# Expert tile count no longer rounded up to whole rounds of four, with the loops, index prefetch and final waits of every engine adjusted

A Trainium2 kernel in raw Bass, reviewed for correctness before it was run.

## The reference

~~~python
import numpy as np
import jax
import jax.numpy as jnp
def _softmax(x, axis=-1):
    return jax.nn.softmax(x, axis=axis)
def _gelu(x):
    return jax.nn.gelu(x, approximate=True)
def _silu(x):
    return jax.nn.silu(x)
def _sigmoid(x):
    return jax.nn.sigmoid(x)
def _layernorm(x, axis=-1, eps=1e-05):
    m = jnp.mean(x, axis=axis, keepdims=True)
    v = jnp.var(x, axis=axis, keepdims=True)
    return (x - m) / jnp.sqrt(v + eps)
def _scatter_add(tgt, idx, src, axis=0):
    return tgt.at[idx].add(src)
def _segment_sum(src, seg, n):
    return jax.ops.segment_sum(src, seg, n)
kernel_name = 'mk_adaln_ffn_d1_seqx_r8_032b1b'
def setup_inputs(seed: int=0):
    np.random.seed(seed)
    _w = jnp.asarray
    def _rec_inputs():
        import jax
        import jax.numpy as jnp
        _rk = jax.random.key(seed)
        x = -8.015e-05 + 0.9999 * jax.random.normal(jax.random.fold_in(_rk, 1), (64, 32, 256), jnp.float32)
        _lenS = 32 - jax.random.randint(jax.random.fold_in(_rk, 7), (64,), 0, max(1, 32 // 4) + 1, jnp.int32)
        _lenS2 = 32 - jax.random.randint(jax.random.fold_in(_rk, 8), (64,), 0, max(1, 32 // 4) + 1, jnp.int32)
        cond_1024 = 0.00191187 + 0.999416 * jax.random.normal(jax.random.fold_in(_rk, 11), (64, 128), jnp.float32)
        return (x, cond_1024)
    x, cond_1024 = _rec_inputs()
    def _L0_cond_setup():
        import jax, jax.numpy as jnp
        import numpy as np
        B, N, V_DIM, Q_DIM = (32, 100, 256, 128)
        key = jax.random.key(seed)
        k1, k2, k3, k4 = jax.random.split(key, 4)
        v = jax.random.normal(k1, (B, N, V_DIM), dtype=jnp.float32)
        q = jax.random.normal(k2, (B, Q_DIM), dtype=jnp.float32)
        W3 = jax.random.normal(k3, (Q_DIM, V_DIM), dtype=jnp.float32) * (1.0 / np.sqrt(Q_DIM))
        b3 = jnp.zeros((V_DIM,), dtype=jnp.float32)
        W2 = jax.random.normal(k4, (V_DIM, V_DIM), dtype=jnp.float32) * (1.0 / np.sqrt(V_DIM))
        b2 = jnp.zeros((V_DIM,), dtype=jnp.float32)
        return {'v': v, 'q': q, 'W3': W3, 'b3': b3, 'W2': W2, 'b2': b2}
    _L0_cond_all = _L0_cond_setup()
    _L0_cond_in = {k: v for k, v in _L0_cond_all.items() if k in ('W3', 'b3', 'W2', 'b2')}
    del _L0_cond_all
    def _L0_ffn_setup():
        import jax, jax.numpy as jnp
        import numpy as np
        from jax import lax
        H = 256
        I = 176
        E = 16
        TOP_K = 6
        IS = 2 * I
        def _swiglu(x, w13_, w2_):
            gu = x @ w13_.T
            g, u = jnp.split(gu, 2, axis=-1)
            return jax.nn.silu(g) * u @ w2_.T
        key = jax.random.key(seed)
        ks = jax.random.split(key, 6)
        return {'hidden_states': jax.random.normal(ks[0], (1, 256, H), jnp.float32), 'gate_w': jax.random.normal(ks[1], (E, H), jnp.float32) * 0.02, 'w13': jax.random.normal(ks[2], (E, 2 * I, H), jnp.float32) * 0.02, 'w2': jax.random.normal(ks[3], (E, H, I), jnp.float32) * 0.02, 'sw13': jax.random.normal(ks[4], (2 * IS, H), jnp.float32) * 0.02, 'sw2': jax.random.normal(ks[5], (H, IS), jnp.float32) * 0.02}
    _L0_ffn_all = _L0_ffn_setup()
    _L0_ffn_in = {k: v for k, v in _L0_ffn_all.items() if k in ('gate_w', 'w13', 'w2', 'sw13', 'sw2')}
    del _L0_ffn_all
    return {'x': x, 'cond_1024': cond_1024, 'L0_cond_W3': _L0_cond_in['W3'], 'L0_cond_b3': _L0_cond_in['b3'], 'L0_cond_W2': _L0_cond_in['W2'], 'L0_cond_b2': _L0_cond_in['b2'], 'L0_ffn_gate_w': _L0_ffn_in['gate_w'], 'L0_ffn_w13': _L0_ffn_in['w13'], 'L0_ffn_w2': _L0_ffn_in['w2'], 'L0_ffn_sw13': _L0_ffn_in['sw13'], 'L0_ffn_sw2': _L0_ffn_in['sw2']}
def reference(x, cond_1024, L0_cond_W3, L0_cond_b3, L0_cond_W2, L0_cond_b2, L0_ffn_gate_w, L0_ffn_w13, L0_ffn_w2, L0_ffn_sw13, L0_ffn_sw2):
    import jax
    import jax.numpy as jnp
    def _L0_cond_ref(v, q, W3, b3, W2, b2):
        import jax, jax.numpy as jnp
        import numpy as np
        B, N, V_DIM, Q_DIM = (32, 100, 256, 128)
        q_emb = jax.nn.relu(q @ W3 + b3)
        n = v.shape[1]
        v_sum = jnp.sum(v, axis=1, keepdims=True)
        x = (n * v + v_sum) * q_emb[:, None, :]
        return jax.nn.relu(x @ W2 + b2)
    def _L0_ffn_ref(hidden_states, gate_w, w13, w2, sw13, sw2):
        import jax, jax.numpy as jnp
        import numpy as np
        from jax import lax
        H = 256
        I = 176
        E = 16
        TOP_K = 6
        IS = 2 * I
        def _swiglu(x, w13_, w2_):
            gu = x @ w13_.T
            g, u = jnp.split(gu, 2, axis=-1)
            return jax.nn.silu(g) * u @ w2_.T
        B, S, Hd = hidden_states.shape
        x = hidden_states.reshape(-1, Hd)
        T = x.shape[0]
        scores = jax.nn.softmax(x @ gate_w.T, axis=-1)
        topk_w, topk_ids = lax.top_k(scores, TOP_K)
        topk_w = topk_w / (topk_w.sum(-1, keepdims=True) + 1e-20)
        combine = jnp.einsum('tk,tke->te', topk_w, jax.nn.one_hot(topk_ids, E, dtype=topk_w.dtype))
        def body(acc, ew):
            w13_e, w2_e, c_e = ew
            y = _swiglu(x, w13_e, w2_e)
            return (acc + c_e[:, None] * y, None)
        out, _ = lax.scan(body, jnp.zeros_like(x), (w13, w2, combine.T))
        out = out + _swiglu(x, sw13, sw2)
        return out.reshape(B, S, Hd)
    x = x + _L0_ffn_ref(_L0_cond_ref(x, cond_1024, L0_cond_W3, L0_cond_b3, L0_cond_W2, L0_cond_b2), L0_ffn_gate_w, L0_ffn_w13, L0_ffn_w2, L0_ffn_sw13, L0_ffn_sw2)
    return x
_drawn_inputs = setup_inputs
def setup_inputs(seed=0):
    import zlib
    import numpy as np
    out = dict(_drawn_inputs(seed))
    spreads = {'L0_cond_b3': (0.0, 0.1), 'L0_cond_b2': (0.0, 0.8)}
    factors = {}
    for name, (base, spread) in spreads.items():
        noise = np.random.default_rng([zlib.crc32(name.encode()), seed]).standard_normal(out[name].shape)
        drawn = base * np.exp(spread * noise) if base else spread * noise
        out[name] = jnp.asarray(drawn.astype(out[name].dtype))
    for name, factor in factors.items():
        out[name] = (out[name] * factor).astype(out[name].dtype)
    return out
~~~

## The kernel before

This version passed the check below.

Parts that the change does not touch are left out, as marked.

~~~python
from contextlib import ExitStack
import concourse.bass as bass
from concourse import mybir
from concourse.alu_op_type import AluOpType as ALU
P = 128
F32 = mybir.dt.float32
F32R = mybir.dt.float32r
BF16 = mybir.dt.bfloat16
F16 = mybir.dt.float16
I32 = mybir.dt.int32
U32 = mybir.dt.uint32
ACT = mybir.ActivationFunctionType
AX = mybir.AxisListType
RING = 4
LAG = 6
AHEAD = 3
def reuse(eng, sem, value):
    if not (isinstance(value, int) and value <= 0):
        eng.wait_ge(sem, value)
def adaln_moe_ffn(nc, x_rows, xT, qT, w3, b3, w2c, b2, gateT, w13T, w2T, sw13T, sw2T,
                  ident, tri, ones, iota_e, iota_k, iota_p, token1, out, top_k):
    T, H = x_rows.shape
    KC = H // P
    B = qT.shape[1]
    N = T // B
    E = gateT.shape[2]
    I2 = w13T.shape[3]
    I = I2 // 2
    IC = I // KC
    SJ = sw2T.shape[1]
    GT = 512
    NG = T // GT
    BG = GT // N
    TG = GT // P
    TT = T // P
    TK = TT * top_k
    NT = -(-(TK + E - 1) // RING) * RING
    EARLY = NG // 2
    W = H + 2 * top_k
    assert NT <= P
    hid_dram = nc.dram_tensor("hid_rows", (T, W), F32, kind="Internal").ap()
    sums = [nc.dram_tensor(f"sum{i}", (T + P, H), F32, kind="Internal").ap() for i in range(2)]
    late_dram = nc.dram_tensor("late_hid", (NG - EARLY, P, KC, GT), F32, kind="Internal").ap()
    with ExitStack() as ctx:
        def sb(name, shape, dt=F32):
            return ctx.enter_context(nc.sbuf_tensor(name, shape, dt))
        def sem(name):
            return ctx.enter_context(nc.semaphore(name))
        w13_hi = sb("w13_hi", [P, E, KC, I2], F32R)
        w13_lo = sb("w13_lo", [P, E, KC, I2], F32R)
        w2_hi = sb("w2_hi", [IC, E, KC, H], F32R)
        w2_lo = sb("w2_lo", [IC, E, KC, H], F32R)
        SW13, SW2 = KC * 2 * SJ * P, SJ * H
        def shared_weights(a):
            return (a[:, 0:SW13].rearrange("p (k v n) -> p k v n", k=KC, v=2),
                    a[:, SW13:SW13 + SW2].rearrange("p (j n) -> p j n", j=SJ))
        with nc.sbuf_tensor("x_gathered", [P, RING, W], F32) as xg:
            pass
        act_rest = sb("act_lo", [P, RING, W], F32R)
        x_hi = sb("x_hi", [P, 2, KC * P], F32R)
        x_lo = sb("x_lo", [P, 2, KC * P], F32R)
        sil_h = sb("silu_and_h", [P, 4, I])
        sil, hid_e = sil_h[:, 0:2], sil_h[:, 2:4]
        a_hi = sb("a_hi", [IC, 2, KC * P], F32R)
        a_lo = sb("a_lo", [IC, 2, KC * P], F32R)
        y_sb = sb("y_sb", [P, RING, H])
        gidx = sb("gather_index", [P, RING], U32)
        sidx = sb("scatter_index", [P, RING], U32)
        EL = 2
        SEL = TK * E
        R_END = GT * KC + SEL
        front_words = R_END + EARLY * KC * GT + TG * H + P * top_k + NT * top_k
        HL, SWN = (NG - EARLY) * KC * GT, SW13 + SW2
        assert 2 * HL + SWN <= front_words
        with nc.sbuf_tensor("arena", [P, front_words], F32) as arena, nc.sbuf_tensor("sw", [P, SWN], F32) as sw:
# ... lines 76 to 85 left out
        LATE_X = E - -(-(NG - 2) * KC * GT // (KC * I2))
# ... lines 87 to 101 left out
        OHL, OHH = P * top_k // 2, NT * top_k // 2
# ... lines 103 to 107 left out
        SPLIT = 256
# ... lines 109 to 111 left out
        def late_groups(a):
            return a.rearrange("p (g k n) -> p g k n", g=NG - EARLY, k=KC)
        hid_l = late_groups(hid_raw)
        hid_hi_lo = late_groups(hid_h), late_groups(late[:, 0:HL])
        sw_hi, sw_lo = shared_weights(sw_h), shared_weights(sw_rest)
        free = w13_hi[:, :, :, :].rearrange("p e k n -> p (e k n)").bitcast(F32)
        group_sums = [free[:, n * TG * H:(n + 1) * TG * H].rearrange("p (t n) -> p t n", t=TG) for n in range(NG + 2)]
        sum_a, sum_b = group_sums[:NG], group_sums[NG:]
        act_l, act_lo = (a[:, :, :].rearrange("p r n -> p (r n)")[:, 0:2 * GT].rearrange("p (b n) -> p b n", b=2)
                         for a in (xg, act_rest))
        act_hi = [x_hi[:, :, :].rearrange("p b n -> p (b n)"), late[:, 2 * HL + SWN:2 * HL + SWN + GT]]
        assert 2 * KC * P == GT and 2 * HL + SWN + GT <= front_words
        def r_words(a, n):
            return oh[1][:, a:a + n]
        TE = TT * E
        shifted = r_words(0, TE).rearrange("p (t e) -> p t e", e=E)
        expd = r_words(TE, TE).rearrange("p (t e) -> p t e", e=E)
        score = r_words(2 * TE, TE).rearrange("p (t e) -> p t e", e=E)
        slot_te = r_words(0, TE).rearrange("p (t e) -> p t e", e=E)
        top = r_words(3 * TE, TT * 8).rearrange("p (t k) -> p t k", k=8)
        topi = r_words(3 * TE + TT * 8, TT * 8).bitcast(U32).rearrange("p (t k) -> p t k", k=8)
        w_tok = sb("w_tok", [P, TT, 2, top_k])
        rsmall = sb("rsmall", [P, 3, TT])
        slot = sb("slot", [P, TK])
        slot_i = r_words(TE, 2 * TK).bitcast(I32).rearrange("p (v n) -> p v n", v=2)
        slot_lo = sb("slot_lo", [P, TK], F16)
        slot_hi = sb("slot_hi", [P, TK], F16)
        mask = sb("mask", [P, TT + 1, E], BF16)
        esm = sb("esm", [P, 6, E])
        esi = sb("esi", [P, 2, E], I32)
        te_p = sb("te_p", [P, 1])
        te_diag = sb("te_diag", [P, P], BF16)
        te_all = sb("te_all", [P, NT])
        te = sb("te", [1, NT + 2 * RING], I32)
        idx_f = r_words(TE, NT)
        idx_t = r_words(2 * TE, NT)
        g_all = sb("g_all", [P, NT], U32)
        s_all = sb("s_all", [P, NT], U32)
        w_pick = sb("w_pick", [P, RING, top_k])
        w_slot = sb("w_slot", [P, RING])
        past_end = sb("past_end", [P, 1])
        ident_sb = sb("ident_sb", [P, P])
        tri_sb = sb("tri_sb", [P, P], BF16)
        ones_sb = sb("ones_sb", [P, P], BF16)
        iota_e_sb = sb("iota_e_sb", [P, E])
        iota_p_sb = sb("iota_p_sb", [P, 1])
        token1_sb = sb("token1_sb", [P, TT])
        q_sb = sb("q_sb", [P, B])
        w3_sb = sil_h[:, 0:2].rearrange("p a n -> p (a n)")[:, 0:H]
        vsum = sil_h[:, 2:4].rearrange("p a n -> p (a n)")[:, 0:2 * KC * BG].rearrange("p (b k n) -> p b k n", b=2, k=KC)
        qemb = sb("qemb", [P, KC, B])
        b3_sb = sb("b3_sb", [P, KC])
        b2_sb = sb("b2_sb", [P, KC])
        gate_sb = sb("gate_sb", [P, KC, E])
        zeros_h = sb("zeros_h", [P, P], F16)
        assert OHL + 2 * OHH + H <= SEL
        zero_row = sel[:, SEL - H:]
        gu_x = ctx.enter_context(nc.psum_tensor("gu_x", [P, 4, GT], F32))
        h_y = ctx.enter_context(nc.psum_tensor("h_y", [P, 4, GT], F32))
        ps_gu, ps_x = [gu_x[:, 0], gu_x[:, 1]], [gu_x[:, 2], gu_x[:, 3]]
        ps_h, ps_y = [h_y[:, 0], h_y[:, 1]], [h_y[:, 2], h_y[:, 3]]
        ps_rank, ps_logit, ps_idx = ps_h[0], ps_h[1], ps_h[1]
        s_q = sem("q_loaded")
        s_w2c = sem("w2c_loaded")
        s_c1 = sem("b2_gate_loaded")
        s_c2 = sem("constants_loaded")
        s_sw = sem("shared_weights_loaded")
# ... lines 179 to 214 left out
        s_base = sem("base_ready")
        s_basest = sem("base_stored")
        s_gi = sem("gather_index_ready")
        s_xgin = [sem(f"x_gathered{i}") for i in range(RING)]
        s_t1 = sem("x_transposed")
        s_xhi = sem("x_hi_ready")
        s_xlo = sem("x_lo_ready")
        s_gu = sem("gate_up_in_psum")
        s_sil = sem("silu_ready")
        s_h = sem("h_ready")
        s_t2 = sem("h_transposed")
        s_ahi = sem("a_hi_ready")
        s_alo = sem("a_lo_ready")
        s_yps = sem("y_in_psum")
        s_yout = sem("y_ready")
        s_scat = [sem(f"y_scattered{i}") for i in range(RING)]
        s_carry = sem("carries_a_wait")
        s_hl = sem("late_hid_loaded")
        s_lhi = sem("late_operands_hi")
        s_llo = sem("late_operands_lo")
        s_acthi = sem("act_hi_ready")
        s_actlo = sem("act_lo_ready")
        s_suma = [sem(f"sum_loaded{g}") for g in range(NG)]
        s_add = sem("sums_added")
        s_done = sem("late_half_done")
        s_out = sem("out_stored")
        block = ctx.enter_context(nc.Block())
        def steps(eng, body, last, begin=None):
            rounds = range(-(-last // RING))
            for q in rounds[:1]:
                args = (begin(q),) if begin else ()
                for r in range(RING):
                    body(q * RING + r, r, q, *args)
            with eng.Fori(1, NT // RING) as q:
                args = (begin(q),) if begin else ()
                for r in range(RING):
                    body(q * RING + r, r, q, *args)
            for q in rounds[NT // RING:]:
                args = (begin(q),) if begin else ()
                for r in range(last - q * RING):
                    body(q * RING + r, r, q, *args)
        SPLIT_AT = 2
        def rounds_with_splits(eng, body, last, split):
            first = SPLIT_AT
            for src, hi, lo, n in splits:
                with eng.Fori(first, first + n) as q:
                    split(src, hi, lo, q - first, q - SPLIT_AT)
                    for r in range(RING):
                        body(q * RING + r, r, q)
                first += n
            with eng.Fori(first, last) as q:
                for r in range(RING):
                    body(q * RING + r, r, q)
        def live(t):
            return not isinstance(t, int) or 0 <= t < NT
        assert EARLY == 2 and SJ == 3 and TT == 16
        def pair(body, q):
            for b in range(2):
                body(2 * q + b, b)
        PIECES = [(e, part) for e in range(E) for part in range(2)]
        def split_piece(w13, w2, n):
            e, part = PIECES[n]
            return w13[:, e] if part == 0 else w2[:, e]
        SUM_ORDER = list(range(EARLY, NG)) + list(range(EARLY))
        @block.sync
        def _(sp):
            sp.dma_start(x_g[0][:, 0], xT[:, 0, 0:GT]).then_inc(s_x0[0], 16)
            sp.dma_start(w3_sb, w3).then_inc(s_q, 16)
            sp.dma_start(q_sb[:, :], qT).then_inc(s_q, 16)
            sp.dma_start(b3_sb[:, :], b3).then_inc(s_q, 16)
            sp.dma_start(w2c_sb, w2c).then_inc(s_w2c, 16)
# ... lines 286 to 297 left out
            for dst, src in ((ident_sb, ident), (tri_sb, tri), (ones_sb, ones), (iota_e_sb, iota_e),
                             (iota_p_sb, iota_p), (token1_sb, token1)):
                sp.dma_start(dst[:, :], src).then_inc(s_c2, 16)
            sp.dma_start(iota_k_sb, iota_k).then_inc(s_c2, 16)
            for i in range(1, E // EL):
                if i > 2:
                    sp.wait_ge(s_whi, 2 * EL * (i - 2))
                load_weights(i)
                if i == 3:
                    sp.dma_start(sw13, sw13T).then_inc(s_sw, 16)
                    sp.dma_start(sw2, sw2T).then_inc(s_sw, 16)
            def rows_of(dram, g):
                return dram[g * GT:(g + 1) * GT, :].rearrange("(t p) n -> p t n", p=P)
            sp.dma_start(sums[0][T:T + P, :], x_rows[0:P, :]).then_inc(s_sum0, 16)
            sp.dma_start(sums[1][T:T + P, :], x_rows[0:P, :]).then_inc(s_sum0, 16)
            for g in range(NG):
                sp.dma_start(sums[0][g * GT:(g + 1) * GT, :], x_rows[g * GT:(g + 1) * GT, :]).then_inc(s_sum0, 16)
            sp.wait_ge(s_w, 1)
            sp.dma_start(hid_dram[:, H:W].rearrange("(t p) k -> p t k", p=P),
                         w_tok[:, :, :, :].rearrange("p t a k -> p t (a k)")).then_inc(s_wst, 16)
            sp.wait_ge(s_zero, 3)
            for g in range(EARLY, NG):
                sp.dma_start(rows_of(sums[1], g), zero_row.unsqueeze(1).to_broadcast([P, TG, H])).then_inc(s_sum0, 16)
            for g in range(EARLY):
                sp.wait_ge(s_base, (g + 1) * 2)
                sp.dma_start(rows_of(sums[1], g), base[g]).then_inc(s_basest, 16)
            sp.wait_ge(s_basest, 16 * EARLY)
            sp.wait_ge(s_late, 16 * (NG - EARLY))
            sp.wait_ge(s_sum0, 16 * (2 + NG + NG - EARLY))
            sp.wait_ge(s_yout, LAG + 1)
            for g in range(NG - EARLY):
                sp.dma_start(hid_l[:, g], late_dram[g]).then_inc(s_hl, 16)
            for r in range(RING):
                sp.wait_ge(s_scat[r], 16 * (NT // RING))
            for n, g in enumerate(SUM_ORDER):
                if n >= 2:
                    sp.wait_ge(s_add, n - 1)
                sp.dma_start(sum_a[g], rows_of(sums[0], g)).then_inc(s_suma[g], 16)
                sp.dma_start(sum_b[n % 2], rows_of(sums[1], g)).then_inc(s_suma[g], 16)
            for n, g in enumerate(SUM_ORDER):
                if g < EARLY:
                    sp.wait_ge(s_add, n + 1)
                    sp.dma_start(rows_of(out, g), sum_a[g]).then_inc(s_out, 16)
            for g in range(EARLY, NG):
                for b in range(2):
                    sp.wait_ge(s_done, 2 * (g - EARLY) + b + 1)
                    at_t = g * GT + b * GT // 2
                    sp.dma_start(out[at_t:at_t + GT // 2, :].rearrange("(t p) n -> p t n", p=P),
                                 sum_a[g][:, 2 * b:2 * b + 2, :]).then_inc(s_out, 16)
            sp.wait_ge(s_out, 16 * (EARLY + 2 * (NG - EARLY)))
        @block.gpsimd
        def _(pool):
            for n in range(len(PIECES)):
                pool.wait_ge(s_whi, n + 1)
                lo = split_piece(w13_lo, w2_lo, n)
                nc.gpsimd.tensor_sub(lo, lo.bitcast(F32), split_piece(w13_hi, w2_hi, n).bitcast(F32)).then_inc(s_wlo, 1)
            for b in range(2):
                pool.wait_ge(s_rowst[b], 16 * (NG // 2))
            pool.wait_ge(s_wst, 16)
            pool.wait_ge(s_late, 16 * (NG - EARLY))
            def step(s, r, q):
                if live(s):
                    pool.wait_ge(s_gi, s + 1)
                    pool.sem_inc(s_carry, 1)
                    nc.gpsimd.indirect_dma_start(
                        out=xg[:, r, :], out_offset=None, in_=hid_dram,
                        in_offset=bass.IndirectOffsetOnAxis(ap=gidx[:, r:r + 1], axis=0),
                        bounds_check=T - 1, oob_is_err=True).then_inc(s_xgin[r], 16)
                t, rt = s - LAG, (r - LAG) % RING
                if isinstance(t, int) and t == 0:
                    pool.wait_ge(s_sum0, 16 * (2 + NG + NG - EARLY))
                    pool.wait_ge(s_basest, 16 * EARLY)
                if live(t):
                    pool.wait_ge(s_yout, s + 1)
                    reuse(pool, s_scat[(rt - 2) % RING], 16 * (q + (r - LAG - 2) // RING + 1))
                    pool.sem_inc(s_carry, 1)
                    nc.gpsimd.indirect_dma_start(
                        out=sums[r % 2], out_offset=bass.IndirectOffsetOnAxis(ap=sidx[:, rt:rt + 1], axis=0),
                        in_=y_sb[:, rt, :], in_offset=None, compute_op=ALU.add,
                        bounds_check=T + P - 1, oob_is_err=True).then_inc(s_scat[rt], 16)
            for s in range(3 * RING):
                step(s, s % RING, s // RING)
            with pool.Fori(3, NT // RING) as q:
                for r in range(RING):
                    step(q * RING + r, r, q)
            for s in range(NT, NT + LAG):
                step(s, s % RING, s // RING)
            for r in range(RING):
                pool.wait_ge(s_scat[r], 16 * (NT // RING))
            for n, g in enumerate(SUM_ORDER):
                pool.wait_ge(s_suma[g], 32)
                nc.gpsimd.tensor_tensor(sum_a[g], sum_a[g], sum_b[n % 2], ALU.add).then_inc(s_add, 1)
        def shared_act(n):
            return (act_f if n < EARLY * SJ else act_l)[:, n % 2]
        SHIFTED = 2 * KC * NG + 2
        @block.scalar
        def _(act):
            split = [0]
            def split_hi(count):
                for _ in range(count):
                    n = split[0]
                    if n < len(PIECES):
                        act.wait_ge(s_raw[PIECES[n][0] // EL], 32)
                        nc.scalar.activation(split_piece(w13_hi, w2_hi, n), split_piece(w13_lo, w2_lo, n).bitcast(F32),
                                             ACT.Copy).then_inc(s_whi, 1)
                        split[0] += 1
            act.wait_ge(s_qps, 1)
            for k in range(KC):
                last = nc.scalar.activation(qemb[:, k], ps_h[0][:, k * B:(k + 1) * B], ACT.Relu, bias=b3_sb[:, k:k + 1])
            last.then_inc(s_qemb, 1)
            def to_rows(g):
                if g >= 2:
                    act.wait_ge(s_rowst[g % 2], 16 * (g // 2))
                for i in range(TG):
                    act.wait_ge(s_tr, g * TG + i + 1)
                    nc.scalar.activation(rows_g[g % 2][:, i], ps_x[i % 2][:, 0:H], ACT.Copy).then_inc(s_row, 1)
                act.wait_ge(s_row, (g + 1) * TG)
                act.dma_start(hid_dram[g * GT:(g + 1) * GT, 0:H].rearrange("(t p) n -> p t n", p=P),
                              rows_g[g % 2]).then_inc(s_rowst[g % 2], 16)
            act.wait_ge(s_c1, 16 * 2)
            for g in range(NG):
                act.wait_ge(s_cond, g + 1)
                bank = ps_gu if g % 2 == 0 else ps_y
                for m in range(KC):
                    nc.scalar.activation(hid[g][:, m], bank[m], ACT.Relu, bias=b2_sb[:, m:m + 1]).then_inc(s_hid, 1)
                if g >= EARLY:
                    act.wait_ge(s_hid, (g + 1) * KC)
                    act.dma_start(late_dram[g - EARLY], hid[g]).then_inc(s_late, 16)
                if g:
                    to_rows(g - 1)
                split_hi(4 if g < NG - 1 else 2)
            assert 2 * LATE_X >= split[0]
            def shared_silu(n):
                act.wait_ge(s_sgu, n + 1)
                reuse(act, s_sdown, n - 1)
                nc.scalar.activation(shared_act(n), gu_x[:, 2 * (n % 2)], ACT.Silu).then_inc(s_ssil, 1)
            def base_copy(g):
                act.wait_ge(s_sdown, (g + 1) * SJ)
                for b in range(2):
                    v = base[g][:, 2 * b:2 * b + 2, :].rearrange("p t n -> p (t n)")
                    nc.scalar.activation(v, ps_y[b], ACT.Copy).then_inc(s_base, 1)
            def scale_one_hots(t, b):
                tok = slice(t, t + 1)
                reuse(act, s_idxmm, t - 1)
                act.wait_ge(s_hi1, t + 1)
                nc.scalar.activation(hi_tok[b], hi1[b], ACT.Copy, scale=token1_sb[:, tok]).then_inc(s_hit, 1)
            act.wait_ge(s_v, SHIFTED)
            nc.scalar.activation(expd, shifted, ACT.Exp).then_inc(s_exp, 1)
            to_rows(NG - 1)
            act.wait_ge(s_rowst[0], 16 * (NG // 2))
            shared_silu(0)
            split_hi(6)
            shared_silu(1)
            split_hi(6)
            shared_silu(2)
            split_hi(6)
            assert split[0] == len(PIECES)
            pair(scale_one_hots, 0)
            shared_silu(3)
            for q in range(1, 4):
                pair(scale_one_hots, q)
            base_copy(0)
            pair(scale_one_hots, 4)
            shared_silu(4)
            for q in range(5, TT // 2):
                pair(scale_one_hots, q)
            shared_silu(5)
            def step(s, r, q):
                if isinstance(s, int) and s == 2:
                    base_copy(1)
                if live(s):
                    act.wait_ge(s_t1, s + 1)
                    nc.scalar.activation(x_hi[:, r % 2], ps_x[r % 2][:, 0:KC * P], ACT.Copy).then_inc(s_xhi, 1)
                if live(s - 1):
                    act.wait_ge(s_gu, s + 1)
                    nc.scalar.activation(sil[:, (r - 1) % 2], ps_gu[(r - 1) % 2][:, 0:I], ACT.Silu).then_inc(s_sil, 1)
                if live(s - 2):
                    act.wait_ge(s_t2, s + 1)
                    nc.scalar.activation(a_hi[:, r % 2], ps_h[r % 2][0:IC, 0:KC * P], ACT.Copy).then_inc(s_ahi, 1)
            act.sem_inc(s_sil, 1)
            act.sem_inc(s_ahi, 2)
            def split(src, hi, lo, c, done):
                nc.scalar.activation(hi[:, bass.ds(c * SPLIT, SPLIT)], src[:, bass.ds(c * SPLIT, SPLIT)], ACT.Copy)\
                  .then_inc(s_lhi, 1)
            for s in range(SPLIT_AT * RING):
                step(s, s % RING, s // RING)
            act.wait_ge(s_hl, 16 * (NG - EARLY))
            rounds_with_splits(act, step, NT // RING, split)
            for s in range(NT, NT + 3):
                step(s, s % RING, s // RING)
            for n in range(EARLY * SJ, NG * SJ):
                shared_silu(n)
                act.wait_ge(s_smul, n + 1)
                nc.scalar.activation(act_hi[n % 2], act_l[:, n % 2], ACT.Copy).then_inc(s_acthi, 1)
        @block.vector
        def _(dve):
            count = [0]
            def chain(ins):
                count[0] += 1
                ins.then_inc(s_v, 1)
                dve.wait_ge(s_v, count[0])
            nc.vector.memset(zeros_h[:, :], 0.0)
            nc.vector.memset(te[:, :], 0).then_inc(s_zero, 1)
            nc.vector.memset(mask[:, TT, :], 0.0).then_inc(s_zero, 1)
            for g in range(NG):
                for k in range(KC):
                    dve.wait_ge(s_x0[k] if g == 0 else s_xin[g], 16)
                    xk = x_g[g][:, k].rearrange("p (b n) -> p b n", n=N)
                    sum_k = vsum[:, g % 2, k, :]
                    chain(nc.vector.tensor_reduce(sum_k, xk, AX.X, ALU.add))
                    chain(nc.vector.scalar_tensor_tensor(xk, xk, float(N), sum_k.unsqueeze(2).to_broadcast([P, BG, N]),
                                                         ALU.mult, ALU.add))
                    if g == 0 and k == 0:
                        dve.wait_ge(s_qemb, 1)
                    q_k = qemb[:, k, g * BG:(g + 1) * BG].unsqueeze(2).to_broadcast([P, BG, N])
                    nc.vector.tensor_tensor(xk, xk, q_k, ALU.mult).then_inc(s_z, 1)
            def per_tile(a):
                return a.unsqueeze(2).to_broadcast([P, TT, E])
            def shared_mul(n):
                dve.wait_ge(s_ssil, n + 1)
                a = shared_act(n)
                nc.vector.tensor_tensor(a, a, gu_x[:, 2 * (n % 2) + 1], ALU.mult).then_inc(s_smul, 1)
            rmax, esum, rec = (rsmall[:, n, :] for n in range(3))
            lg = ps_logit[:, 0:TE].rearrange("p (t e) -> p t e", e=E)
            dve.wait_ge(s_gate, NG)
            dve.wait_ge(s_c2, 16 * 7)
            chain(nc.vector.tensor_reduce(rmax, lg, AX.X, ALU.max))
            chain(nc.vector.tensor_tensor(shifted, lg, per_tile(rmax), ALU.subtract))
            assert count[0] == SHIFTED
            dve.wait_ge(s_exp, 1)
            chain(nc.vector.tensor_reduce(esum, expd, AX.X, ALU.add))
            chain(nc.vector.reciprocal(rec, esum))
# ... lines 530 to 540 left out
            chain(nc.vector.tensor_tensor(sel4, eidx.unsqueeze(3).to_broadcast([P, TT, top_k, E]),
                                          iota_e_sb[:, :].unsqueeze(1).unsqueeze(1).to_broadcast([P, TT, top_k, E]),
                                          ALU.is_equal))
            with nc.allow_low_precision("a mask of zeros and ones"):
                nc.vector.tensor_reduce(mask[:, 0:TT, :], sel.rearrange("p (t k e) -> p t e k", k=top_k, e=E),
                                        AX.X, ALU.add).then_inc(s_mask, 1)
# ... lines 547 to 554 left out
            tiles, ends, begin, zero, le = (esm[:, n, :] for n in range(5))
            dve.wait_ge(s_rank, 1)
            chain(nc.vector.tensor_scalar(esi[:, 0, :], ps_rank[:, TE:TE + E], float(P - 1), None, ALU.add))
            chain(nc.vector.tensor_scalar(esi[:, 1, :], esi[:, 0, :], 7, None, ALU.arith_shift_right))
# ... lines 559 to 572 left out
            chain(nc.vector.tensor_reduce(slot[:, :], sel_v, AX.X, ALU.add))
            chain(nc.vector.tensor_copy(slot_i[:, 0, :], slot[:, :]))
            chain(nc.vector.tensor_scalar(slot_i[:, 1, :], slot_i[:, 0, :], P - 1, None, ALU.bitwise_and))
            chain(nc.vector.tensor_copy(slot_lo[:, :], slot_i[:, 1, :]))
            chain(nc.vector.tensor_scalar(slot_i[:, 1, :], slot_i[:, 0, :], 7, None, ALU.arith_shift_right))
            chain(nc.vector.tensor_copy(slot_hi[:, :], slot_i[:, 1, :]))
            def one_hots(t, b):
                of_tile = slice(t * top_k, (t + 1) * top_k)
                for dst, of_slot, n, ready, read in ((hi1[b], slot_hi, NT, s_hi1, s_hit), (lo1[b], slot_lo, P, s_oh, s_idxmm)):
                    reuse(dve, read, t - 1)
                    nc.vector.tensor_tensor(dst, iota_k_sb[:, 0:n],
                                            of_slot[:, of_tile].unsqueeze(1).to_broadcast([P, n, top_k]),
                                            ALU.is_equal).then_inc(ready, 1)
            shared_mul(2)
            pair(one_hots, 0)
            dve.wait_ge(s_teps, 1)
            nc.vector.tensor_copy(te[:, 3:3 + NT], ps_rank[0:1, 0:NT]).then_inc(s_te, 1)
            nc.vector.tensor_copy(te_all[:, :], ps_rank[:, 0:NT])
            nc.vector.memset(zero_row, 0.0).then_inc(s_zero, 1)
            pair(one_hots, 1)
            shared_mul(3)
            for q in range(2, 6):
                pair(one_hots, q)
            shared_mul(4)
            for q in range(6, TT // 2):
                pair(one_hots, q)
            def gather_index(s, r):
                col = slice(s, s + 1) if isinstance(s, int) else bass.ds(s, 1)
                nc.vector.tensor_copy(gidx[:, r:r + 1], g_all[:, col]).then_inc(s_gi, 1)
            dve.wait_ge(s_idxps, 1)
            chain(nc.vector.tensor_copy(idx_f, ps_idx[:, 0:NT]))
            chain(nc.vector.tensor_scalar(g_all[:, :], idx_f, -1.0, 0.0, ALU.add, ALU.max))
            dve.wait_ge(s_late, 16 * (NG - EARLY))
            for s in range(AHEAD):
                gather_index(s, s)
            chain(nc.vector.tensor_scalar(past_end[:, :], iota_p_sb[:, 0:1], float(T + 1), None, ALU.add))
            chain(nc.vector.tensor_scalar(idx_t, idx_f, 0.0, past_end[:, 0:1], ALU.is_equal, ALU.mult))
            chain(nc.vector.scalar_tensor_tensor(s_all[:, :], idx_f, -1.0, idx_t, ALU.add, ALU.add))
            shared_mul(5)
            def step(s, r, q):
                if live(s):
                    dve.wait_ge(s_xhi, s + 1)
                    col = slice(s, s + 1) if isinstance(s, int) else bass.ds(s, 1)
                    nc.vector.scalar_tensor_tensor(w_pick[:, r], xg[:, r, H + top_k:W], te_all[:, col],
                                                   xg[:, r, H:H + top_k],
                                                   ALU.is_equal, ALU.mult, accum_out=w_slot[:, r:r + 1])
                    nc.vector.tensor_tensor(x_lo[:, r % 2], ps_x[r % 2][:, 0:KC * P], x_hi[:, r % 2].bitcast(F32),
                                            ALU.subtract).then_inc(s_xlo, 1)
                if not isinstance(s, int) or s + AHEAD < NT:
                    gather_index(s + AHEAD, (r + AHEAD) % RING)
                if live(s - 1):
                    b = (r - 1) % 2
                    dve.wait_ge(s_sil, s + 1)
                    nc.vector.scalar_tensor_tensor(hid_e[:, b], sil[:, b], w_slot[:, (r - 1) % RING:(r - 1) % RING + 1], ps_gu[b][:, I:I2],
                                                   ALU.mult, ALU.mult).then_inc(s_h, 1)
                if live(s - 2):
                    dve.wait_ge(s_ahi, s + 1)
                    nc.vector.tensor_tensor(a_lo[:, r % 2], ps_h[r % 2][0:IC, 0:KC * P], a_hi[:, r % 2].bitcast(F32),
                                            ALU.subtract).then_inc(s_alo, 1)
                if live(s - 3):
                    rt = (r - 3) % RING
                    reuse(dve, s_scat[rt], 16 * (q + (r - 3) // RING))
                    t = s - 3
                    col = slice(t, t + 1) if isinstance(t, int) else bass.ds(t, 1)
                    nc.vector.tensor_copy(sidx[:, rt:rt + 1], s_all[:, col])
                    dve.wait_ge(s_yps, s + 1)
                    nc.vector.tensor_copy(y_sb[:, rt], ps_y[rt % 2][:, 0:H]).then_inc(s_yout, 1)
            dve.sem_inc(s_xlo, 1)
            dve.sem_inc(s_h, 2)
            dve.sem_inc(s_alo, 3)
            dve.sem_inc(s_yout, LAG)
            for s in range(2 * RING):
                step(s, s % RING, s // RING)
            def split(src, hi, lo, c, done):
                at_c = bass.ds(c * SPLIT, SPLIT)
                dve.wait_ge(s_lhi, done + 1)
                nc.vector.tensor_tensor(lo[:, at_c], src[:, at_c], hi[:, at_c].bitcast(F32),
                                        ALU.subtract).then_inc(s_llo, 1)
            rounds_with_splits(dve, step, NT // RING - 1, split)
            for s in range(NT - RING, NT + 3):
                step(s, s % RING, s // RING)
            def add_shared(i):
                dve.wait_ge(s_sdown, (EARLY + i + 1) * SJ)
                dve.wait_ge(s_add, i + 1)
                for b in range(2):
                    v = sum_a[EARLY + i][:, 2 * b:2 * b + 2, :].rearrange("p t n -> p (t n)")
                    nc.vector.tensor_tensor(v, v, h_y[:, 2 * i + b], ALU.add).then_inc(s_done, 1)
            for n in range(EARLY * SJ, NG * SJ):
                shared_mul(n)
                dve.wait_ge(s_acthi, n - EARLY * SJ + 1)
                nc.vector.tensor_tensor(act_lo[:, n % 2], act_l[:, n % 2], act_hi[n % 2].bitcast(F32),
                                        ALU.subtract).then_inc(s_actlo, 1)
            for i in range(NG - EARLY):
                add_shared(i)
        @block.tensor
        def _(pe):
            pe.wait_ge(s_q, 16 * 3)
            for k in range(KC):
                last = nc.tensor.matmul(ps_h[0][:, k * B:(k + 1) * B], w3_sb[:, k * P:(k + 1) * P], q_sb[:, :],
                                        start=True, stop=True)
            last.then_inc(s_qps, 1)
            pe.wait_ge(s_w2c, 16)
            def transpose(dst, src):
                return nc.tensor.matmul(dst, src, ident_sb[:, :], is_transpose=True, start=True, stop=True)
            def logits(g):
                pe.wait_ge(s_hid, (g + 1) * KC)
                if g == 0:
                    pe.wait_ge(s_c1, 16 * 2)
                    pe.wait_ge(s_c2, 16 * 7)
                for i in range(TG):
                    c = (g * TG + i) * E
                    for k in range(KC):
                        last = nc.tensor.matmul(ps_logit[:, c:c + E], hid[g][:, k, i * P:(i + 1) * P], gate_sb[:, k],
# ... lines 686 to 739 left out
            def zero_pass(start):
                return nc.tensor.matmul(ps_idx[:, 0:NT], zeros_h[:, :], zeros_h[:, 0:NT],
                                        start=start, stop=not start, skip_group_check=True)
            shared_gu(0)
            to_rows(NG - 1)
# ... lines 745 to 779 left out
            def experts(q):
                at = slice(q * RING, (q + 2) * RING) if isinstance(q, int) else bass.ds(q * RING, 2 * RING)
                return nc.values_load_multi_w_load_instructions(
                    te[0:1, at], engines=(mybir.EngineType.PE,), min_val=0, max_val=E - 1,
                    skip_runtime_bounds_check_because="te is a count of experts, cut to E - 1")[1]
            def step(s, r, q, tile_expert):
                if live(s):
                    pe.wait_ge(s_xgin[r], 16 * q + 16)
# ... lines 788 to 790 left out
                if live(s - 1):
                    b = (r - 1) % 2
                    e = tile_expert[r + 2]
                    if isinstance(s, int) and s == 1:
                        pe.wait_ge(s_wlo, len(PIECES))
                    pe.wait_ge(s_xlo, s + 1)
                    n = 0
# ... lines 798 to 809 left out
                if live(s - 3):
                    b = (r - 3) % 2
                    e = tile_expert[r]
                    if isinstance(s, int) and s == 3:
                        pe.wait_ge(s_base, 2 * EARLY)
                    pe.wait_ge(s_alo, s + 1)
# ... lines 816 to 824 left out
            pe.sem_inc(s_yps, 3)
            steps(pe, step, NT + 3, experts)
            def late_gu(n):
                i, j = n // SJ - EARLY, n % SJ
# ... lines 829 to 848 left out
            pe.wait_ge(s_llo, sum(n for _, _, _, n in splits))
            pe.wait_ge(s_yout, LAG + NT)
            for n in range(EARLY * SJ, NG * SJ):
                late_gu(n)
# ... lines 853 to 856 left out
_OUT = "out_0_dram"
def kernel(**inputs):
    import numpy as np
    import concourse.bacc as bacc
    import ml_dtypes
    from concourse.bass_utils import run_bass_kernel_spmd
    a = {k: np.asarray(v) for k, v in inputs.items()}
    x = a["x"]
    B, N, H = x.shape
    T, KC = B * N, H // P
    w13, w2, sw13, sw2 = (a["L0_ffn_" + n] for n in ("w13", "w2", "sw13", "sw2"))
    E, I2 = w13.shape[:2]
    I = I2 // 2
    IS = sw13.shape[0] // 2
    SJ = -(-IS // P)
    TT = T // P
# ... lines 873 to 879 left out
    ins = {
# ... lines 881 to 895 left out
        "iota_e": np.tile(ar(E, dtype=np.float32), (P, 1)),
        "iota_k": np.tile(np.repeat(ar(P).astype(np.float16), 6).reshape(P, 6), (P, 1, 1)),
# ... lines 898 to 902 left out
    aps = {k: nc.dram_tensor(k, v.shape, mybir.dt.from_np(v.dtype), kind="ExternalInput").ap() for k, v in ins.items()}
    aps["out"] = nc.dram_tensor(_OUT, (T, H), F32, kind="ExternalOutput").ap()
# ... lines 905 to 908 left out
~~~

## The change

The routed part of the layer processes 128-row tiles in rounds of RING = 4 on every engine. The worst case needs only TK + E - 1 = 111 tiles, so this version drops the padding tile that rounded NT to 112. Full rounds stay in hardware loops bounded by a new ROUNDS = NT // RING, and the three left-over tiles run in the unrolled tails together with the pipeline drain. The scatter waits count each ring slot's own number of tiles, and the first four gather indices are prepared up front.

~~~diff
--- before.py
+++ after.py
@@ -33,9 +33,10 @@
     BG = GT // N
     TG = GT // P
     TT = T // P
     TK = TT * top_k
-    NT = -(-(TK + E - 1) // RING) * RING
+    NT = TK + E - 1
+    ROUNDS = NT // RING
     EARLY = NG // 2
     W = H + 2 * top_k
     assert NT <= P
     hid_dram = nc.dram_tensor("hid_rows", (T, W), F32, kind="Internal").ap()
@@ -141,9 +142,9 @@
         esi = sb("esi", [P, 2, E], I32)
         te_p = sb("te_p", [P, 1])
         te_diag = sb("te_diag", [P, P], BF16)
         te_all = sb("te_all", [P, NT])
-        te = sb("te", [1, NT + 2 * RING], I32)
+        te = sb("te", [1, (ROUNDS + 3) * RING], I32)
         idx_f = r_words(TE, NT)
         idx_t = r_words(2 * TE, NT)
         g_all = sb("g_all", [P, NT], U32)
         s_all = sb("s_all", [P, NT], U32)
@@ -244,13 +245,13 @@
             for q in rounds[:1]:
                 args = (begin(q),) if begin else ()
                 for r in range(RING):
                     body(q * RING + r, r, q, *args)
-            with eng.Fori(1, NT // RING) as q:
+            with eng.Fori(1, ROUNDS) as q:
                 args = (begin(q),) if begin else ()
                 for r in range(RING):
                     body(q * RING + r, r, q, *args)
-            for q in rounds[NT // RING:]:
+            for q in rounds[ROUNDS:]:
                 args = (begin(q),) if begin else ()
                 for r in range(last - q * RING):
                     body(q * RING + r, r, q, *args)
         SPLIT_AT = 2
@@ -327,9 +328,9 @@
             sp.wait_ge(s_yout, LAG + 1)
             for g in range(NG - EARLY):
                 sp.dma_start(hid_l[:, g], late_dram[g]).then_inc(s_hl, 16)
             for r in range(RING):
-                sp.wait_ge(s_scat[r], 16 * (NT // RING))
+                sp.wait_ge(s_scat[r], 16 * len(range(r, NT, RING)))
             for n, g in enumerate(SUM_ORDER):
                 if n >= 2:
                     sp.wait_ge(s_add, n - 1)
                 sp.dma_start(sum_a[g], rows_of(sums[0], g)).then_inc(s_suma[g], 16)
@@ -376,15 +377,15 @@
                         in_=y_sb[:, rt, :], in_offset=None, compute_op=ALU.add,
                         bounds_check=T + P - 1, oob_is_err=True).then_inc(s_scat[rt], 16)
             for s in range(3 * RING):
                 step(s, s % RING, s // RING)
-            with pool.Fori(3, NT // RING) as q:
+            with pool.Fori(3, ROUNDS) as q:
                 for r in range(RING):
                     step(q * RING + r, r, q)
-            for s in range(NT, NT + LAG):
+            for s in range(ROUNDS * RING, NT + LAG):
                 step(s, s % RING, s // RING)
             for r in range(RING):
-                pool.wait_ge(s_scat[r], 16 * (NT // RING))
+                pool.wait_ge(s_scat[r], 16 * len(range(r, NT, RING)))
             for n, g in enumerate(SUM_ORDER):
                 pool.wait_ge(s_suma[g], 32)
                 nc.gpsimd.tensor_tensor(sum_a[g], sum_a[g], sum_b[n % 2], ALU.add).then_inc(s_add, 1)
         def shared_act(n):
@@ -481,10 +482,10 @@
                   .then_inc(s_lhi, 1)
             for s in range(SPLIT_AT * RING):
                 step(s, s % RING, s // RING)
             act.wait_ge(s_hl, 16 * (NG - EARLY))
-            rounds_with_splits(act, step, NT // RING, split)
-            for s in range(NT, NT + 3):
+            rounds_with_splits(act, step, ROUNDS, split)
+            for s in range(ROUNDS * RING, NT + 3):
                 step(s, s % RING, s // RING)
             for n in range(EARLY * SJ, NG * SJ):
                 shared_silu(n)
                 act.wait_ge(s_smul, n + 1)
@@ -602,9 +603,9 @@
             dve.wait_ge(s_idxps, 1)
             chain(nc.vector.tensor_copy(idx_f, ps_idx[:, 0:NT]))
             chain(nc.vector.tensor_scalar(g_all[:, :], idx_f, -1.0, 0.0, ALU.add, ALU.max))
             dve.wait_ge(s_late, 16 * (NG - EARLY))
-            for s in range(AHEAD):
+            for s in range(AHEAD + 1):
                 gather_index(s, s)
             chain(nc.vector.tensor_scalar(past_end[:, :], iota_p_sb[:, 0:1], float(T + 1), None, ALU.add))
             chain(nc.vector.tensor_scalar(idx_t, idx_f, 0.0, past_end[:, 0:1], ALU.is_equal, ALU.mult))
             chain(nc.vector.scalar_tensor_tensor(s_all[:, :], idx_f, -1.0, idx_t, ALU.add, ALU.add))
@@ -617,9 +618,9 @@
                                                    xg[:, r, H:H + top_k],
                                                    ALU.is_equal, ALU.mult, accum_out=w_slot[:, r:r + 1])
                     nc.vector.tensor_tensor(x_lo[:, r % 2], ps_x[r % 2][:, 0:KC * P], x_hi[:, r % 2].bitcast(F32),
                                             ALU.subtract).then_inc(s_xlo, 1)
-                if not isinstance(s, int) or s + AHEAD < NT:
+                if not isinstance(s, int) or 0 < s < NT - AHEAD:
                     gather_index(s + AHEAD, (r + AHEAD) % RING)
                 if live(s - 1):
                     b = (r - 1) % 2
                     dve.wait_ge(s_sil, s + 1)
@@ -647,10 +648,10 @@
                 at_c = bass.ds(c * SPLIT, SPLIT)
                 dve.wait_ge(s_lhi, done + 1)
                 nc.vector.tensor_tensor(lo[:, at_c], src[:, at_c], hi[:, at_c].bitcast(F32),
                                         ALU.subtract).then_inc(s_llo, 1)
-            rounds_with_splits(dve, step, NT // RING - 1, split)
-            for s in range(NT - RING, NT + 3):
+            rounds_with_splits(dve, step, ROUNDS - 1, split)
+            for s in range((ROUNDS - 1) * RING, NT + 3):
                 step(s, s % RING, s // RING)
             def add_shared(i):
                 dve.wait_ge(s_sdown, (EARLY + i + 1) * SJ)
                 dve.wait_ge(s_add, i + 1)
~~~

## The check

The check is the build for the chip, then a run in the instruction-level simulator with its race detector on. The run must end, and the outputs must be finite and agree with the reference within bounds. The ways it can end:

A. it passes
B. a data race: two accesses to the same memory (SBUF, PSUM or DRAM) that nothing orders, a PSUM bank conflict among them
C. a semaphore race: a wait that different increments can meet, or an increment or clear that is not ordered with a wait and can change what the wait sees
D. deadlock or hang: instructions wait on each other for ever, whether the build finds the cycle, the simulator stops, or the run times out
E. NaN or inf turns up in an output or on the way
F. wrong values: finite, but they differ from the reference by more than the check allows
G. a read of memory that was never written or still holds another tile's data, or an access out of bounds
H. the build refuses the kernel: no space, an operand or instruction that the hardware rules do not allow, or a check of the builder such as low-precision accumulation
I. the chip stops the program with an error

## The review, before the run

Numbers: T = 2048, E = 16, top_k = 6, TK = 96. NT goes from 112 to 111 and ROUNDS is 27, so 108 tiles are in whole rounds and tiles 108 to 110 are left over.

**Capacity.** The sum of ceil(c_e/128) is at most (12288 + 16·127)/128, floored, which is 111. No routed row is lost.

**Shapes.** `te` is still 120 words. `te[:, 3:3 + NT]` fills 3..113 and the memset covers the rest. `experts(28)` reads 112..119, which is in bounds. OHH = 333 is exact. The late operands need 6912 words of 7066. Safe.

**Gather index.** The prologue makes 0..3 and step 0 makes none. Steps 1..103 make 4..106 and the static steps 104..107 make 107..110. Pool's `s_gi >= s + 1` matches. Column 0 is rewritten at step 1 after `s_xhi >= 2`, so gather 0 has landed. Safe.

**Pool.** Static steps 0..11, the loop 12..107, then 108..116. The last scatter is t = 110. Slot counts are 28, 28, 28, 27, as `len(range(r, NT, RING))` says. Safe.

**ACT and DVE.** ACT loops to 107, then runs 108..113. DVE loops to 103, then runs 104..113. Each step runs once, and `s_yout` ends at 6 + 111 = 117, the value PE waits for. Safe.

**PE, through `steps(pe, step, NT + 3, experts)`.** This deserves the least trust. `last` is 114 and `rounds` is range(29). The loop covers q = 1..26, and `rounds[ROUNDS:]` is now two rounds, 27 and 28. The tail body is `for r in range(last - q * RING)`, with no cap at RING.
- For q = 27 the range is 114 - 108 = 6, so r runs 0..5 and the steps are 108..113.
- For q = 28 the range is 2, so steps 112 and 113 run again.

Before the change the tail held only q = 28 with range 3, so the missing cap did not matter.

The first pass is sound. With r = 4 and 5 the parity is right, `tile_expert[r]` has 8 entries, and `s_xgin[r]` is used only for live s.

The second pass repeats three things: the transpose of tile 110, the down projection of tile 109 into `ps_y[1]`, and that of tile 110 into `ps_y[0]`. All of its waits are already met, so it does not stall.

*`ps_h[0]`:* the first step 113 waited for `s_alo >= 114`, which is a_lo of tile 110. ACT and DVE have therefore finished reading the bank. Ordered.

*`ps_y[1]`:* in its step 112 DVE issues a_lo of tile 110, which brings s_alo to 114. Only afterwards does it wait for `s_yps >= 113` and run `nc.vector.tensor_copy(y_sb[:, rt], ps_y[rt % 2][:, 0:H])` for tile 109. The last thing PE learned from DVE is s_alo = 114, which precedes that copy. PE's second product for tile 109 therefore writes a bank that DVE may still be reading.

*`ps_y[0]`:* DVE copies tile 110 once s_yps reaches 114. PE's second step 113 overwrites the bank without waiting for that copy. The wait that would order it, `pe.wait_ge(s_yout, LAG + NT)`, comes only after `steps` returns.

In a normal step the s_alo wait does protect the bank, because a_lo of tile t follows the copy of tile t - 2 in DVE order. It cannot protect the same tile's own bank. Some lines of PE's y block are not shown, but a wait written for reuse two tiles later would not cover this repeat either.

The repeat recomputes the same numbers, and PE may well reach the bank after the copy has ended. Values could come out right, so the fault is the missing order. The Trainium skill's PSUM page also says that a TensorE write meeting a VectorE read in one bank and quadrant is a hardware collision, even on the same bytes.

**Semaphores.** The extra increments of s_yps (and presumably s_t2) come from PE alone, in order, and no visible later wait depends on them. No hang follows. Numerics are unchanged.

Chances: A 6%, B 83%, C 2%, D 2%, E 1%, F 2%, G 1%, H 2%, I 1%.

Forecast: B

## The result

The version failed with a data race.

~~~text
PsumBankConflict: PSUM bank conflict (core 0): PE WRITE(h_y) and the earlier DVE READ(h_y) both use PSUM bank 7, partitions 0-31, and nothing orders them: the earlier instruction is DVE instruction #933 and engine PE is only synchronized with DVE instructions through #931. Two engines may not access one 2048-byte PSUM bank within the same 32-partition quadrant at the same time, reads included and whether or not their bytes overlap (here partitions 0-127 on DVE and 0-127 on PE): the bank is one single-ported RAM per partition and the hardware does not arbitrate. On trn2 the NEFF runs to completion and NRT reports TRAINIUM_NC_ERROR_TYPE_PSUM_COLLISION (NRT_EXEC_COMPLETED_WITH_ERR, code 1004), a colliding read can return corrupted data and a colliding Activation or DVE write is mostly dropped; measured for every pairing of a PE write, an Activation read or write and a DVE read or write in one block, clean across quadrants and across banks. Order the two with a semaphore wait, or put them on different banks. (neuron-cc's scheduler fences such pairs, in a pass concourse does not run; Tile serializes the accesses to each PSUM bank.)
Prior Instruction I-1731 : DVE TensorCopy wait:S[y_in_psum]>=113 out=[dt.float32@y_sb_set+256:[[1024, 128], [1, 256]]] in=[dt.float32@h_y_set+1536:[[2048, 128], [1, 256]]]  update:S[y_ready]++1
Current Instruction I-2779 :  PE Matmult out=[dt.float32@h_y_set+1536:[[2048, 128], [1, 256]]] in=[dt.float32r@w2_hi_set:R[PE_tmp_2777][[8192, 88], [1, 256]], dt.float32r@a_hi_set+256:[[512, 88], [1, 128]]] start_tensor_calc=True stop_tensor_calc=False tile_size=(128, 128) tile_position=(0, 0) 
~~~

## The repair

A later version passed the same check. Against the failing version:

~~~diff
--- before.py
+++ after.py
@@ -246,19 +246,19 @@
                 args = (begin(q),) if begin else ()
                 for r in range(RING):
                     body(q * RING + r, r, q, *args)
             with eng.Fori(1, ROUNDS) as q:
                 args = (begin(q),) if begin else ()
                 for r in range(RING):
                     body(q * RING + r, r, q, *args)
             for q in rounds[ROUNDS:]:
                 args = (begin(q),) if begin else ()
-                for r in range(last - q * RING):
+                for r in range(min(RING, last - q * RING)):
                     body(q * RING + r, r, q, *args)
         SPLIT_AT = 2
         def rounds_with_splits(eng, body, last, split):
             first = SPLIT_AT
             for src, hi, lo, n in splits:
                 with eng.Fori(first, first + n) as q:
                     split(src, hi, lo, q - first, q - SPLIT_AT)
                     for r in range(RING):
                         body(q * RING + r, r, q)
~~~

## Why

The fault is in `steps`, which only PE is shown to call, through `steps(pe, step, NT + 3, experts)`. Its tail body was `for r in range(last - q * RING)`, with no limit at RING. That is right only if the tail holds at most one round.

Before the change NT was 112, `last` 115 and `rounds` range(29). `rounds[NT // RING:]` held round 28 alone, with 115 - 112 = 3 steps. After it, NT is 111, `last` 114 and ROUNDS 27. `rounds[ROUNDS:]` holds rounds 27 and 28.
- Round 27 runs 114 - 108 = 6 steps, 108 to 113.
- Round 28 runs 114 - 112 = 2 steps, 112 and 113 again.

Step 112 does the down projection of tile 109, and step 113 that of tile 110. PE therefore computes both twice, while DVE copies each result once.

The message fits the repeat of step 112.
- The DVE copy waits for `S[y_in_psum]>=113`. The semaphore starts at 3 (`pe.sem_inc(s_yps, 3)`), so at one increment per tile, 113 means tile 109. Its output `y_sb_set+256` is ring slot 1, and 109 mod 4 = 1.
- Its input `h_y_set+1536` is `h_y[:, 3]`, which is `ps_y[1]`. The PE Matmult writes that same slice.
- The first product for tile 109 must precede that copy, because the copy waits for it. A later write to the same bank, with `a_hi_set+256` (half 1) as operand, fits the repeat.

The relevant wait in the printed part of PE's y block is `pe.wait_ge(s_alo, s + 1)`. `s_alo` starts at 3, so a_lo of tile 110 brings it to 114, which PE's first step 113 awaits. DVE's step 112 issues that a_lo subtraction, then the `sidx` copy, then the `y_sb` copy. If these are #931, #932 and #933, "only synchronized with DVE instructions through #931" follows exactly. In ordinary steps the same wait protects a bank reused two tiles later. It cannot protect the bank of the tile itself.

The repair is one line: `for r in range(min(RING, last - q * RING))`. Round 27 becomes 108 to 111 and round 28 becomes 112 and 113, so each step runs once. This is a cure: the second write no longer exists, and no wait was added to quiet the checker. The repaired version passed with all other lines of the change kept. The 111-tile count, `te` size, per-slot scatter counts, gather prefetch and tails of the other engines were therefore not at fault.

The evidence does not settle whether the repeat of tile 110 in `ps_y[0]` would also be reported, since only one conflict is shown. Nor does it settle whether the outputs would have been wrong. Parts of PE's step are left out, so the single increment per tile is inferred.

## On a chip

It can do harm: the Trainium skill's PSUM page says that a TensorE write overlapping a VectorE read of one bank and quadrant raises a collision error (status 1004), and that the colliding read mostly returns wrong data. Whether PE's repeated matmul would actually meet the copy in time on a chip is not shown; only the missing order is.

## The review in hindsight

The review forecast B and named the fault. The deciding step was to put numbers into the helper that the change barely touched: "For q = 27 the range is 114 - 108 = 6", followed by round 28 repeating 112 and 113. It then asked what PE last learned from DVE, and found that "s_alo = 114" precedes the copy of tile 109. The tool's bank, its waited value 113 and its synchronisation point agree with that.

One remark held but left a point out. The review said that "The repeat recomputes the same numbers" and that "Values could come out right". The reported Matmult has `start_tensor_calc=True stop_tensor_calc=False`, so it is the first of a group and overwrites the finished sum with a partial product. A read falling inside the repeated group could take that partial sum even without a bank collision. The final contents are the same; those on the way are not. This did not affect the forecast.

## What to carry to other kernels

When a trip count stops being a multiple of the unroll factor, recount every loop tail, including those in shared helpers. A tail that once covered one short round may now cover two, and each full round in it needs a limit at the unroll factor. List the step numbers each engine runs and check that every step appears exactly once. A wait that guards a bank for reuse two tiles later does not by itself order a repeat of the same tile against its reader, even when every wait is already met and nothing stalls.
